# A change to a kernel

A Trainium2 kernel in raw Bass. Each change is traced through the code before it is run; then its result is given, and at the end why.

## The inputs

From the reference program:

~~~python
kernel_name = 'mk_decoder_postln_d1_seqx_r8_126d8b'
~~~

The reference program's inputs, by name, type and shape:

~~~text
x: float32 [4, 512, 128]
ctx_768: float32 [4, 154, 96]
L0_attn_W_in: float32 [128, 32]
L0_attn_b_in: float32 [32]
L0_attn_W_dt1: float32 [128, 64]
L0_attn_b_dt1: float32 [64]
L0_attn_W_dt2: float32 [64, 128]
L0_attn_b_dt2: float32 [128]
L0_attn_A: float32 [1, 1, 128, 16]
L0_attn_D: float32 [128]
L0_xattn_q_w: float32 [128, 128]
L0_xattn_q_b: float32 [128]
L0_xattn_kv_w: float32 [96, 256]
L0_xattn_kv_b: float32 [256]
L0_xattn_proj_w: float32 [128, 128]
L0_xattn_proj_b: float32 [128]
L0_ffn_router_w: float32 [128, 8]
L0_ffn_w_in: float32 [8, 128, 128]
L0_ffn_b_in: float32 [8, 128]
L0_ffn_w_out: float32 [8, 128, 128]
L0_ffn_b_out: float32 [8, 128]
~~~

## The kernel

This version passes the check below. Parts that the changes do not touch are left out, as marked.

~~~python
import concourse.bass as bass
from concourse import mybir
from contextlib import ExitStack
B, L, D, N, R = 4, 512, 128, 16, 64
HEADS, HD = 16, 8
MC, DC = 154, 96
MREM = MC - 128
MPAD = 32
E, NT = 8, L // 128
DT_MIN, DT_MAX, EPS = 1e-7, 1e6, 1e-5
SCALE = float(HD) ** -0.5
MAXROW = 96
KS = MAXROW + 3
def pack_layout():
    widths = [("w_in", 2 * N), ("w_dt1", R), ("w_dt2", D), ("A", N), ("D", 1), ("b_dt2", 1), ("b_dt1", 1),
              ("b_in", 1), ("eye3", E), ("ident", 128), ("centre", 128), ("iota", NT * E),
              ("q_w", D), ("q_b", 1), ("k_w", D), ("k_b", 1), ("v_w", D), ("v_b", D), ("p_w", D), ("p_b", 1),
              ("r_w", E), ("e_bin", E), ("e_bout", D), ("e_win", E * D), ("e_wout", E * D)]
    at, out = 0, {}
    for name, w in widths:
        out[name] = (at, w)
        at += w
    return out, at
ST_ITEMS = [(r, s) for r in range(4) for s in range(5)]
N_ST = len(ST_ITEMS)
N_BC = 4
N_ABAR = 8
N_GL = 3
MX_GROUPS = -(-HEADS // 3)
def plan():
    tasks = []
    def add(stage, at, engine, name, i=0):
        tasks.append((at, len(tasks), engine, stage, name, i))
    for q, at in enumerate((-30, 10, 24, 40)):
        for d, engine, name in (
                (0, "pe", "bc"), (0.5, "act", "bc"), (1, "sp", "bc"), (0.6, "pe", "z1"), (1, "act", "z1"), (2, "pe", "z2"),
                (3, "act", "z"), (4, "act", "softplus"), (16, "dve", "dt")):
            add(0, at + d, engine, name, q)
    scan_at = [2 + 3.4 * n for n in range(8)] + [32.5 + 3 * n for n in range(8)]
    add(1, -3, "dve", "cur")
    for n, t in enumerate(scan_at):
        ahead = scan_at[n - 2] if n >= 2 else -2 + 2 * n
        if n % 2 == 0:
            add(1, scan_at[n - 8] + 5 if n >= 8 else -4 + 0.1 * n, "sp", "bcast", n // 2)
        add(1, ahead, "pool", "u", n)
        add(1, 1.1 * n - 1 if n < 8 else max(ahead, 31), "act", "a_bar", n)
        add(1, t - 0.1 if n in (0, 8) else scan_at[n - 1] + 0.1, "dve", "bbar", n)
        add(1, t, "dve", "scan", n)
        add(1, t + 0.2, "dve", "hc", n)
        if n % 2:
            add(1, t + 1.5, "pool", "pair", n // 2)
            add(1, t + 3, "pe", "y", n // 2)
    add(1, 56, "dve", "s1")
    def norm(stage, k, at):
        for d, engine, name in ((0, "pe", "centre"), (1, "act", "square"), (1.7, "pe", "var"),
                                (2.7, "act", "rstd"), (4.2, "dve", "norm")):
            add(stage, at + d, engine, name, k)
    def parts(stage, at, what):
        for d, engine, name in ((0, "act", "first"), (0.7, "pool", "rest"), (2, "act", "second"), (2.7, "pool", "third")):
            add(stage, at + d, engine, name, what)
    add(1, 46, "pool", "ctx")
    add(1, 51, "pe", "k")
    add(1, 51.5, "dve", "k")
    parts(1, 52, "k")
    norm(1, 0, 57)
    add(1, 61.4, "pe", "q")
    add(1, 62.4, "dve", "q")
    parts(1, 63, "q")
    for j in range(3):
        add(2, -1, "sp", "k_stack", j)
    for j in range(3):
        add(2, -0.9, "sp", "q_stack", j)
    add(2, 1, "pe", "v")
    add(2, 7.2, "dve", "v")
    add(2, 3, "act", "res")
    for g in range(NT * MX_GROUPS):
        add(2, 1.5 + 0.87 * g, "pe", "mx", g)
        add(2, 2 + 0.87 * g, "dve", "mx", g)
    add(2, 23, "pe", "mt")
    add(2, 23.5, "dve", "mt")
    parts(2, 24, "m")
    for j, name in enumerate(("first", "second", "third")):
        add(2, (24.8, 26.8, 28)[j], "sp", name, "m")
    for j in range(N_ST):
        at = 31 + 1.5 * j
        add(2, at, "pe", "st", j)
        add(2, at + 0.5, "act", "p", j)
        add(2, at + 1.8, "pe", "pv", j)
    for g, at in ((0, 48), (1, 64)):
        add(2, at, "act", "rden", g)
        add(2, at + 1, "dve", "o", g)
    add(2, 65.5, "pe", "proj")
    add(2, 66.5, "dve", "s2")
    norm(3, 1, 0)
    add(3, 5.8, "pe", "logits")
    add(3, 6.3, "dve", "logits")
    add(3, 6.6, "act", "router_exp")
    add(3, 7.1, "dve", "router")
    add(3, 10.3, "pe", "wt")
    add(3, 10.8, "act", "w_first")
    add(3, 11.5, "pool", "w_rest")
    add(3, 12.8, "act", "w_second")
    add(3, 13.4, "dve", "w_third")
    add(3, 7.6, "act", "gelu_table")
    for e in range(E):
        up = (6.2, 8.5, 11)[e] if e < 3 else 14.2 + 2.2 * (e - 3)
        gate = 14.5 + 2.2 * e
        add(3, up, "pe", "up", e)
        add(3, up + 0.8, "act", "gelu", e)
        add(3, gate - 0.4, "pe", "gate", e)
        add(3, gate, "dve", "gate", e)
        add(3, gate + 0.8, "pe", "down", e)
    add(3, 31.6, "dve", "s3")
    add(3, 30.5, "act", "exp_table")
    norm(3, 2, 33)
    add(3, 38, "sp", "out")
    tasks.sort()
    return {e: [(stage, name, i) for _, _, f, stage, name, i in tasks if f == e] for e in ("pe", "act", "dve", "pool", "sp")}
PLAN = plan()
def decoder_block(nc, xT, ctxT, wpack, bc_dram, out):
    F32, BF16, U32 = mybir.dt.float32, mybir.dt.bfloat16, mybir.dt.uint32
    ALU, ACT, AX = mybir.AluOpType, mybir.ActivationFunctionType, mybir.AxisListType
    cols, WC = pack_layout()
    ctx = ExitStack()
    with ctx:
        def sb(name, shape, dt=F32):
            return ctx.enter_context(nc.sbuf_tensor(name, shape, dt))
        def sem(name):
            return ctx.enter_context(nc.semaphore(name))
        W = sb("W", [128, WC])
# ... lines 131 to 147 left out
        bbar = sb("bbar", [128, 2, L])
        hst = sb("hst", [128, 2, L])
        hc = sb("hc", [128, 4, L])
        hpair = sb("hpair", [128, 2, L])
# ... lines 152 to 154 left out
        res = sb("res", [128, L])
        rstd = [sb(f"rstd{k + 1}", [128, L]) for k in range(3)]
        ccur = sb("ccur", [DC, MC])
        kf = sb("kf", [128, MC])
        kr = sb("kr", [128, MC])
        kp = [sb(f"kp{j}", [128, 128 + MPAD], BF16) for j in range(3)]
        qf = sb("qf", [128, L])
        qr = zlog
        qp = [sb(f"qp{j}", [128, L], BF16) for j in range(3)]
        ks = sb("ks", [KS, HEADS, 128 + MPAD], BF16)
        qs = sb("qs", [KS, HEADS, L], BF16)
        vp = sb("vp", [128, HEADS * 128 + 64])
        vr = sb("vr", [128, 4 * 128 + 64])
        mx = sb("mx", [128, NT, HEADS])
        nmf = bcf[0:HEADS, 1, :]
        nmr = bcf[0:HEADS, 0, :]
        nmp = [sb(f"nmp{j}", [HEADS, L], BF16) for j in range(3)]
# ... lines 172 to 186 left out
        wT = z1[0:E, :]
        wr = z[0:E, :]
        wr2 = sb("wr2", [E, L], BF16)
        ws = sb("ws", [96, L], BF16)
        gl = sb("gl", [128, N_GL, L])
        def ps(name):
            return ctx.enter_context(nc.psum_tensor(name, [128, 512], F32))
        psY, psS0, psS1, psS2, psH0, psG, psU, psM = [ps(n) for n in ("psY", "psS0", "psS1", "psS2", "psH0", "psG", "psU", "psM")]
        psS, psH, psXc = [psS0, psS1, psS2], [psH0, psU], [psM, psU, psM]
        def w(name, rows=128, at=0, n=None):
            first, width = cols[name]
            return W[0:rows, first + at:first + at + (width if n is None else n)]
        ident = w("ident")
        def sems(names):
            return [sem(n) for n in names.split()]
        w1_loaded, w2_loaded, x0_loaded, xr_loaded, c_loaded, consts_set, sel_set, inv_done, zeroed, ones_set, stored = sems(
            "w1_loaded w2_loaded x0_loaded xr_loaded c_loaded consts_set sel_set inv_done zeroed ones_set stored")
        z1_mm, z1_done, z2_mm, z_done, zabs_done, zexp_done, zlog_done, dtr_done, dt_done = sems(
            "z1_mm z1_done z2_mm z_done zabs_done zexp_done zlog_done dtr_done dt_done")
        bc_mm, bcf_done = sems("bc_mm bcf_done")
        bc_stored = [sem(f"bc_stored{q}") for q in range(B)]
        cur_done, s1_done, pair_done, y_mm = sems("cur_done s1_done pair_done y_mm")
        bc_landed = [sem(f"bc_landed{k}") for k in range(N_BC)]
        a_done, u_done, bb_done, h_done, hc_done = sems("a_done u_done bb_done h_done hc_done")
        centre_mm, sq_done, var_mm, lnv_done, rstd_done, ln_done = [
            [sem(f"{n}{k}") for k in range(3)] for n in "centre_mm sq_done var_mm lnv_done rstd_done ln_done".split()]
        c_copied, v_mm, k_mm, res_done, kf_done, v_done, q_mm, qf_done = sems("c_copied v_mm k_mm res_done kf_done v_done q_mm qf_done")
        first, rest, second, third = [{w_: sem(f"{n}_{w_}") for w_ in "kqm"} for n in ("first", "rest", "second", "third")]
        k_stacked, q_stacked, m_stacked = sems("k_stacked q_stacked m_stacked")
        sc_mm, mx_done, mt_mm, nmf_done = sems("sc_mm mx_done mt_mm nmf_done")
# ... lines 217 to 220 left out
        wt_mm, w_first, w_rest, w_second, ws_done = sems("wt_mm w_first w_rest w_second ws_done")
        up_mm, wb_mm, g_done, gw_done, dn_mm, s3_done = sems("up_mm wb_mm g_done gw_done dn_mm s3_done")
        N_MX = NT * MX_GROUPS
        def nth(batch, i=0, per_batch=1):
            return batch * per_batch + i + 1
        def wait_earlier(eng, what, batch, i, per_batch, lag):
            value = batch * per_batch + i + 1 - lag
            if not isinstance(batch, int) or value > 0:
                eng.wait_ge(what, value)
        def landed(p, k):
            return 16 * (p * (N // 2 // N_BC) + k // N_BC + 1)
        def run_steps(walk, fori):
            walk(0, None, None)
            walk(1, 0, None)
            with fori(0, B - 2) as c:
                walk(c + 2, c + 1, c)
            walk(None, B - 1, B - 2)
            walk(None, None, B - 1)
        def step_tasks(engine, p, b, c):
            batch = {0: p if isinstance(p, int) and p == 0 else None, 1: p, 2: b, 3: c}
            return [(name, i, batch[stage]) for stage, name, i in PLAN[engine] if batch[stage] is not None]
        block = ctx.enter_context(nc.Block())
        @block.sync
        def _(sp):
            split = cols["q_w"][0]
            sp.dma_start(W[:, 0:split], wpack[:, 0:split]).then_inc(w1_loaded, 16)
            sp.dma_start(xall[:, 0, :], xT[:, 0, :]).then_inc(x0_loaded, 16)
            sp.dma_start(xall[:, 1:B, :], xT[:, 1:B, :]).then_inc(xr_loaded, 16)
            sp.dma_start(call[:, :, :], ctxT).then_inc(c_loaded, 16)
            sp.dma_start(W[:, split:WC], wpack[:, split:WC]).then_inc(w2_loaded, 16)
            sp.wait_ge(ones_set, 17)
            parts_of = {"first": first, "second": second, "third": third}
            def walk(p, b, c):
                for t, i, batch in step_tasks("sp", p, b, c):
                    if t == "bc":
                        sp.wait_ge(bcf_done, nth(i))
                        sp.dma_start(bc_dram[i, :, :].rearrange("k (r t) -> (k r) t", t=L), bcf[:, i % 2, :]).then_inc(bc_stored[i], 16)
                    elif t == "bcast":
                        if isinstance(p, int) and i == 0:
                            sp.wait_ge(bc_stored[p], 16)
                        wait_earlier(sp, hc_done, p, 2 * i + 1, N, 2 * N_BC)
                        sp.dma_start(bcb[:, i % N_BC, :, :].rearrange("q r t -> q (r t)"),
                                     bc_dram[bass.ds(p, 1), i, :].to_broadcast([128, 4 * L])).then_inc(bc_landed[i % N_BC], 16)
                    elif t == "out":
                        sp.wait_ge(ln_done[2], nth(c))
                        sp.dma_start(out[bass.ds(c, 1), :, :], x3[:, bass.ds(c, 1), :]).then_inc(stored, 16)
                    elif t == "k_stack":
                        sp.wait_ge(third["k"], nth(batch))
                        if c is not None:
                            sp.wait_ge(st_mm, nth(c, N_ST - 1, N_ST))
                        for k in range(3):
                            row = (k * 3 + i) * HD
                            sp.dma_start(ks[row:row + HD, :, :], kp[i][:, :]).then_inc(k_stacked, 16)
                    elif t == "q_stack":
                        sp.wait_ge(third["q"], nth(batch))
                        for j in range(3):
                            row = (i * 3 + j) * HD
                            sp.dma_start(qs[row:row + HD, :, :], qp[i][:, :]).then_inc(q_stacked, 16)
                    elif i == "m":
                        j = ("first", "second", "third").index(t)
                        sp.wait_ge(parts_of[t]["m"], nth(batch))
                        sp.dma_start(qs[MAXROW + j:MAXROW + j + 1, :, :], nmp[j][:, :]).then_inc(m_stacked, 16)
                    else:
                        assert False, t
            run_steps(walk, sp.Fori)
            sp.wait_ge(stored, 16 * B)
        @block.gpsimd
        def _(pool):
            pool.memset(consts[:, 0:1], EPS).then_inc(consts_set, 1)
            pool.memset(consts[:, 1:2], 1.0).then_inc(consts_set, 1)
            pool.memset(mean_w[:, :], 1.0 / D).then_inc(consts_set, 1)
            pool.wait_ge(w1_loaded, 16)
            pool.tensor_copy(sel[:, :, :], w("eye3", 96).unsqueeze(2).to_broadcast([96, E, 128])).then_inc(sel_set, 1)
            whole_of = {"k": (kf[:, :], kr[:, :], [t[:, 0:MC] for t in kp], kf_done),
                        "q": (qf[:, :], qr[:, :], [t[:, :] for t in qp], qf_done),
                        "m": (nmf, nmr, [t[:, :] for t in nmp], nmf_done)}
            def walk(p, b, c):
                for t, i, batch in step_tasks("pool", p, b, c):
                    if t == "u":
                        if i == 0:
                            pool.wait_ge(cur_done, nth(p))
                        wait_earlier(pool, bb_done, p, i, N, 4)
                        k, r = divmod(i, 2)
                        pool.wait_ge(bc_landed[k % N_BC], landed(p, k))
                        pool.tensor_tensor(ub[:, i % 4, :], bcb[:, k % N_BC, r, :], xcur[:, :], ALU.mult).then_inc(u_done, 1)
                    elif t == "pair":
                        pool.wait_ge(hc_done, nth(p, 2 * i + 1, N))
                        wait_earlier(pool, y_mm, p, i, N // 2, 2)
                        pool.tensor_tensor(hpair[:, i % 2, :], hc[:, 2 * i % 4, :], hc[:, (2 * i + 1) % 4, :],
                                           ALU.add).then_inc(pair_done, 1)
                    elif t == "ctx":
                        pool.wait_ge(c_loaded, 16)
                        if b is not None:
                            pool.wait_ge(v_mm, nth(b))
                        pool.tensor_copy(ccur[:, :], call[:, bass.ds(p, 1), :]).then_inc(c_copied, 1)
                    elif t == "rest":
                        whole, left, parts, whole_done = whole_of[i]
                        pool.wait_ge(first[i], nth(batch))
                        pool.tensor_tensor(left, whole, parts[0], ALU.subtract).then_inc(rest[i], 1)
                    elif t == "third":
                        whole, left, parts, whole_done = whole_of[i]
                        pool.wait_ge(second[i], nth(batch))
                        pool.tensor_tensor(parts[2], left, parts[1], ALU.subtract).then_inc(third[i], 1)
                    elif t == "w_rest":
                        pool.wait_ge(w_first, nth(c))
                        pool.tensor_tensor(wr, wT, ws[0:E, :], ALU.subtract).then_inc(w_rest, 1)
                    else:
                        assert False, t
            run_steps(walk, pool.Fori)
        @block.scalar
        def _(act):
            eps, one = consts[:, 0:1], consts[:, 1:2]
# ... lines 333 to 335 left out
            nc.scalar.preload_act_table_set("natural_log_exp_and_others")
            act.wait_ge(w1_loaded, 16)
            act.wait_ge(consts_set, 3)
            def walk(p, b, c):
                if p is None or not isinstance(p, int) or p:
                    nc.scalar.preload_act_table_set("natural_log_exp_and_others")
                for t, i, batch in step_tasks("act", p, b, c):
# ... lines 343 to 361 left out
                    elif t == "a_bar":
                        if i == 0:
                            act.wait_ge(cur_done, nth(p))
                        wait_earlier(act, h_done, p, i, N, N_ABAR)
                        nc.scalar.activation(abar[:, i % N_ABAR, :], dt[:, :], ACT.Exp, scale=w("A", at=i, n=1)).then_inc(a_done, 1)
                    elif t == "square":
                        act.wait_ge(centre_mm[i], nth(batch))
                        nc.scalar.activation(rstd[i][:, :], psXc[i][:, :], ACT.Square).then_inc(sq_done[i], 1)
                    elif t == "rstd":
                        act.wait_ge(var_mm[i], nth(batch))
                        nc.scalar.activation(rstd[i][:, :], psG[:, :], ACT.Ln, bias=eps).then_inc(lnv_done[i], 1)
                        act.wait_ge(lnv_done[i], nth(batch))
                        nc.scalar.activation(rstd[i][:, :], rstd[i][:, :], ACT.Exp, scale=-0.5).then_inc(rstd_done[i], 1)
                    elif t == "first":
                        whole, left, parts, whole_done = whole_of[i]
                        if i == "k":
                            act.wait_ge(zeroed, 6)
                        if b is not None and i != "m":
                            act.wait_ge({"k": k_stacked, "q": q_stacked}[i], nth(b, 143, 144))
                        act.wait_ge(whole_done, nth(batch))
                        nc.scalar.copy(parts[0], whole).then_inc(first[i], 1)
                    elif t == "second":
                        whole, left, parts, whole_done = whole_of[i]
                        act.wait_ge(rest[i], nth(batch))
                        nc.scalar.copy(parts[1], left).then_inc(second[i], 1)
                    elif t == "p":
                        act.wait_ge(st_mm, nth(b, i, N_ST))
                        if i >= 3:
                            act.wait_ge(pv_mm, nth(b, i - 3, N_ST))
                        nc.scalar.activation(pt[:, i % 3, :], psS[i % 3][:, :], ACT.Exp).then_inc(p_done, 1)
                    elif t == "res":
                        if c is not None:
                            act.wait_ge(s2_done, nth(c))
                        nc.scalar.activation(res[:, :], x1[:, :], ACT.Identity, bias=w("p_b")).then_inc(res_done, 1)
                    elif t == "rden":
                        act.wait_ge(pv_mm, nth(b, (i + 1) * N_ST // 2 - 1, N_ST))
                        nc.scalar.activation(rden[:, i, :], psH[i][64:128, :], ACT.Ln).then_inc(lden_done, 1)
                        act.wait_ge(lden_done, nth(b, i, 2))
# ... lines 400 to 407 left out
                    elif t == "w_second":
                        act.wait_ge(w_rest, nth(c))
                        nc.scalar.copy(ws[32:32 + E, :], wr)
                        nc.scalar.copy(wr2[:, :], wr).then_inc(w_second, 1)
                    elif t == "gelu_table":
                        nc.scalar.preload_act_table(ACT.Gelu_apprx_tanh)
# ... lines 414 to 422 left out
                        assert False, t
            run_steps(walk, act.Fori)
        @block.vector
        def _(dve):
            nc.vector.memset(ks[:, :, :].rearrange("p h m -> p (h m)").bitcast(U32), 0).then_inc(zeroed, 1)
            nc.vector.memset(vr[:, :], 0.0).then_inc(zeroed, 1)
            nc.vector.memset(ws[:, :].bitcast(U32), 0).then_inc(zeroed, 1)
            for t in kp:
                nc.vector.memset(t[:, :].bitcast(U32), 0).then_inc(zeroed, 1)
            nc.vector.memset(vp[:, :], 0.0).then_inc(zeroed, 1)
            nc.vector.memset(qs[64:96, :, :].rearrange("p h m -> p (h m)").bitcast(U32), 0).then_inc(zeroed, 1)
            dve.wait_ge(zeroed, 8)
            nc.vector.memset(ks[MAXROW:KS, :, 0:MC], 1.0).then_inc(ones_set, 1)
            def every_136(tile, rows, at, n):
                if n == 1:
                    return tile[rows, at:at + HD].rearrange("p (h c) -> p h c", c=HD)
                return tile[rows, at:at + n * 136].rearrange("p (h c) -> p h c", c=136)[:, :, 0:HD]
            everything = slice(0, 128)
# ... lines 441 to 443 left out
            for j in range(4):
                for r in range(4):
                    o = r * 128 + (r % 2) * 32 + j * HD + 64
                    nc.vector.memset(vr[32 * j:32 * j + MREM, o:o + HD], 1.0).then_inc(ones_set, 1)
            dve.wait_ge(w1_loaded, 16)
            nc.vector.reciprocal(rA[:, :], w("A")).then_inc(inv_done, 1)
            nc.vector.tensor_scalar(onepD[:, :], w("D"), 1.0, None, ALU.add).then_inc(inv_done, 1)
            dve.wait_ge(inv_done, 2)
            def per_tile(ap):
                return ap.unsqueeze(2).to_broadcast([128, NT, E])
            def heads(ap):
                return ap.rearrange("p (h c) -> p h c", c=HD)
            def walk(p, b, c):
                for t, i, batch in step_tasks("dve", p, b, c):
                    if t == "dt":
                        dve.wait_ge(zlog_done, nth(i))
                        nc.vector.scalar_tensor_tensor(out=dtall[:, i, :], in0=z[:, :], scalar=0.0, in1=zlog[:, :],
                                                       op0=ALU.max, op1=ALU.add).then_inc(dtr_done, 1)
                        dve.wait_ge(dtr_done, nth(i))
                        nc.vector.tensor_scalar(dtall[:, i, :], dtall[:, i, :], DT_MIN, DT_MAX, ALU.max, ALU.min).then_inc(dt_done, 1)
                    elif t == "cur":
                        if isinstance(p, int):
                            dve.wait_ge(xr_loaded if p else x0_loaded, 16)
                            dve.wait_ge(dt_done, nth(p))
                        wait_earlier(dve, s1_done, p, 0, 1, 1)
                        nc.vector.tensor_copy(dt[:, :], dtall[:, bass.ds(p, 1), :])
                        nc.vector.tensor_copy(xcur[:, :], xall[:, bass.ds(p, 1), :]).then_inc(cur_done, 1)
                    elif t == "bbar":
                        dve.wait_ge(u_done, nth(p, i, N))
# ... lines 473 to 479 left out
                    elif t == "hc":
                        dve.wait_ge(h_done, nth(p, i, N))
                        k, r = divmod(i, 2)
                        dve.wait_ge(bc_landed[k % N_BC], landed(p, k))
                        wait_earlier(dve, pair_done, p, i // 2, N // 2, 2)
                        nc.vector.scalar_tensor_tensor(out=hc[:, i % 4, :], in0=hst[:, i % 2, :], scalar=rA[:, i:i + 1],
                                                       in1=bcb[:, k % N_BC, 2 + r, :], op0=ALU.mult, op1=ALU.mult).then_inc(hc_done, 1)
                    elif t == "s1":
                        dve.wait_ge(y_mm, nth(p, N // 2 - 1, N // 2))
                        nc.vector.scalar_tensor_tensor(out=lnin[0][:, :], in0=xcur[:, :], scalar=onepD[:, :], in1=psY[:, :],
                                                       op0=ALU.mult, op1=ALU.add).then_inc(s1_done, 1)
                    elif t == "norm":
                        dve.wait_ge(rstd_done[i], nth(batch))
                        if i == 0 and b is not None:
                            dve.wait_ge(res_done, nth(b))
                        dst = (x1[:, :], x2[:, :], x3[:, bass.ds(batch, 1), :])[i]
                        nc.vector.tensor_tensor(dst, psXc[i][:, :], rstd[i][:, :], ALU.mult).then_inc(ln_done[i], 1)
                    elif t == "k":
                        dve.wait_ge(k_mm, nth(batch))
                        nc.vector.tensor_scalar(kf[:, :], psG[:, 0:MC], w("k_b"), None, ALU.add).then_inc(kf_done, 1)
                    elif t == "v":
                        dve.wait_ge(v_mm, nth(b))
                        if c is not None:
                            dve.wait_ge(pv_mm, nth(c, N_ST - 1, N_ST))
                        for g in range(2):
                            for n, i0 in ((7, 0), (1, 7)):
# ... lines 506 to 562 left out
                        dve.wait_ge(mk_done, nth(c))
                        nc.vector.tensor_tensor(mks[:, :, :], mk[:, 0, :, :], mk[:, 1, :, :], ALU.add).then_inc(mks_done, 1)
                        dve.wait_ge(mks_done, nth(c))
                        nc.vector.tensor_tensor(wgt[:, :, :], mks[:, :, :], pe_[:, :, :], ALU.mult).then_inc(wgt_done, 1)
                        dve.wait_ge(wgt_done, nth(c))
                        nc.vector.tensor_tensor(wgn[:, :, :], wgt[:, :, :], per_tile(prs[:, :]), ALU.mult).then_inc(wgn_done, 1)
                    elif t == "w_third":
                        dve.wait_ge(w_second, nth(c))
                        nc.vector.tensor_tensor(ws[64:64 + E, :], wr, wr2[:, :], ALU.subtract).then_inc(ws_done, 1)
                    elif t == "gate":
                        dve.wait_ge(g_done, nth(c, i, E))
                        dve.wait_ge(wb_mm, nth(c, i, E))
                        nc.vector.tensor_tensor(gl[:, i % N_GL, :], gl[:, i % N_GL, :], psG[:, :], ALU.mult).then_inc(gw_done, 1)
# ... lines 576 to 582 left out
        def _(pe):
            mm = nc.tensor.matmul
            pe.wait_ge(w1_loaded, 16)
            pe.wait_ge(sel_set, 1)
            pe.wait_ge(consts_set, 3)
            def walk(p, b, c):
                for t, i, batch in step_tasks("pe", p, b, c):
                    if t == "z1":
                        pe.wait_ge(xr_loaded if i else x0_loaded, 16)
                        wait_earlier(pe, z_done, i, 0, 1, 1)
                        mm(psM[0:R, :], w("w_dt1"), xall[:, i, :], start=True, stop=True).then_inc(z1_mm, 1)
                    elif t == "z2":
                        pe.wait_ge(z1_done, nth(i))
                        mm(psM[:, :], w("w_dt2", R), z1[:, :], start=True, stop=True).then_inc(z2_mm, 1)
                    elif t == "bc":
                        pe.wait_ge(xr_loaded if i else x0_loaded, 16)
                        wait_earlier(pe, bcf_done, i, 0, 1, 1)
                        mm(psS2[0:2 * N, :], w("w_in"), xall[:, i, :], start=True, stop=True).then_inc(bc_mm, 1)
                    elif t == "y":
                        pe.wait_ge(pair_done, nth(p, i, N // 2))
                        if i == 0:
                            wait_earlier(pe, s1_done, p, 0, 1, 1)
                        mm(psY[:, :], ident, hpair[:, i % 2, :], start=(i == 0), stop=(i == N // 2 - 1)).then_inc(y_mm, 1)
                    elif t == "centre":
                        pe.wait_ge((s1_done, s2_done, s3_done)[i], nth(batch))
                        if i == 0:
                            if c is not None:
                                pe.wait_ge(ln_done[2], nth(c))
                            elif p:
                                pe.wait_ge(qf_done, p)
                            else:
                                pe.wait_ge(z_done, B)
                        mm(psXc[i][:, :], w("centre"), lnin[i][:, :], start=True, stop=True).then_inc(centre_mm[i], 1)
                    elif t == "var":
                        pe.wait_ge(sq_done[i], nth(batch))
                        if i == 0:
                            pe.wait_ge(kf_done, nth(p))
                        if i == 1:
                            if b is not None:
                                pe.wait_ge(lnv_done[0], nth(b))
                            else:
                                pe.wait_ge(lnv_done[2], c)
                        mm(psG[:, :], mean_w[:, :], rstd[i][:, :], start=True, stop=True).then_inc(var_mm[i], 1)
                    elif t == "k":
                        pe.wait_ge(w2_loaded, 16)
# ... lines 628 to 630 left out
                        elif p:
                            pe.wait_ge(lnv_done[0], p)
                        mm(psG[:, 0:MC], w("k_w", DC), ccur[:, :], start=True, stop=True).then_inc(k_mm, 1)
                    elif t == "v":
                        if c is not None:
# ... lines 636 to 640 left out
                    elif t == "q":
                        pe.wait_ge(ln_done[0], nth(p))
                        mm(psM[:, :], w("q_w"), x1[:, :], start=True, stop=True).then_inc(q_mm, 1)
                    elif t == "mx":
                        tile, g = divmod(i, MX_GROUPS)
                        if i == 0:
                            pe.wait_ge(zeroed, 8)
                            pe.wait_ge(q_stacked, nth(b, 143, 144))
                            pe.wait_ge(k_stacked, nth(b, 143, 144))
                            if c is not None:
                                pe.wait_ge(p_done, nth(c, N_ST - 1, N_ST))
                            else:
                                pe.wait_ge(bcf_done, B)
# ... lines 654 to 660 left out
                    elif t == "mt":
                        pe.wait_ge(mx_done, nth(b, N_MX - 1, N_MX))
                        pe.wait_ge(v_done, nth(b))
                        for tile in range(NT):
                            nc.tensor.transpose(psH[0][0:HEADS, tile * 128:(tile + 1) * 128], mx[:, tile, :], ident).then_inc(mt_mm, 1)
                    elif t == "st":
                        r, s = ST_ITEMS[i]
# ... lines 668 to 727 left out
def kernel(**inputs):
# ... lines 729 to 735 left out
    def put(name, a):
        first, n = cols[name]
        pack[0:a.shape[0], first:first + n] = a
# ... lines 739 to 749 left out
    put("eye3", _np.tile(_np.eye(32, dtype=_np.float32)[:, 0:E], (3, 1)))
    put("centre", _np.eye(D, dtype=_np.float32) - _np.float32(1 / D))
    put("ident", _np.eye(128, dtype=_np.float32))
    put("iota", _np.tile(_np.arange(E, dtype=_np.float32), (128, NT)))
# ... lines 754 to 758 left out
    put("v_b", _np.tile(kv_b[D:2 * D].reshape(1, D), (128, 1)))
# ... lines 760 to 772 left out
    args = [nc.dram_tensor(n, a.shape, _mybir.dt.from_np(a.dtype), kind="ExternalInput").ap() for n, a in arrays.items()]
    args.append(nc.dram_tensor("bc_rows", (B, N // 2, 4 * L), _mybir.dt.float32, kind="Internal").ap())
    args.append(nc.dram_tensor("out_T", (B, D, L), _mybir.dt.float32, kind="ExternalOutput").ap())
# ... lines 776 to 779 left out
~~~

## The check

Each version is built for the chip and then run in the instruction-level simulator with its race detector on. The run must end, and the outputs must be finite and agree with the reference within bounds. A version can fail by a data race, a semaphore race, a deadlock, NaN or inf, wrong values, a read of memory that it has not written, or a refusal by the build. The simulator fills memory that was never written with NaN and refuses most reads of bytes that still belong to an earlier tile.

## Change 1, to the kernel above

~~~diff
--- before.py
+++ after.py
@@ -27,70 +27,79 @@
 N_ABAR = 8
 N_GL = 3
 MX_GROUPS = -(-HEADS // 3)
+DT_AT, DT_LAG = (-30, 10, 24, 40), 16
+SCAN_AT = (2, 5.4, 9, 12, 15.5, 19, 22.5, 26, 32.5, 35.5, 38.5, 41.5, 44.5, 47.5, 50.5, 53.5)
+U_LAG, ABAR_LAG, PAIR_LAG, Y_LAG = 0, 1.1, 1.5, 4
+S1_AT, K_AT, Q_AT = 58, 50, 63
+V_AT, RES_AT = 9, 5
+MX_AT, MX_STEP, MT_AT = 1.5, 0.87, 23
+ST_AT, ST_STEP, PV_LAG, O_LAG = 31, 1.5, 1.8, 0
+GATE_AT, GATE_STEP, DOWN_LAG, LN2_LAG = 14.5, 2.2, 0.8, 2.5
 def plan():
     tasks = []
     def add(stage, at, engine, name, i=0):
         tasks.append((at, len(tasks), engine, stage, name, i))
-    for q, at in enumerate((-30, 10, 24, 40)):
+    for q, at in enumerate(DT_AT):
         for d, engine, name in (
                 (0, "pe", "bc"), (0.5, "act", "bc"), (1, "sp", "bc"), (0.6, "pe", "z1"), (1, "act", "z1"), (2, "pe", "z2"),
-                (3, "act", "z"), (4, "act", "softplus"), (16, "dve", "dt")):
+                (3, "act", "z"), (4, "act", "softplus"), (DT_LAG, "dve", "dt")):
             add(0, at + d, engine, name, q)
-    scan_at = [2 + 3.4 * n for n in range(8)] + [32.5 + 3 * n for n in range(8)]
     add(1, -3, "dve", "cur")
-    for n, t in enumerate(scan_at):
-        ahead = scan_at[n - 2] if n >= 2 else -2 + 2 * n
+    for n, t in enumerate(SCAN_AT):
+        ahead = SCAN_AT[n - 2] if n >= 2 else -2 + 2 * n
         if n % 2 == 0:
-            add(1, scan_at[n - 8] + 5 if n >= 8 else -4 + 0.1 * n, "sp", "bcast", n // 2)
-        add(1, ahead, "pool", "u", n)
-        add(1, 1.1 * n - 1 if n < 8 else max(ahead, 31), "act", "a_bar", n)
-        add(1, t - 0.1 if n in (0, 8) else scan_at[n - 1] + 0.1, "dve", "bbar", n)
+            add(1, SCAN_AT[n - 8] + 5 if n >= 8 else -4 + 0.1 * n, "sp", "bcast", n // 2)
+        add(1, ahead + U_LAG, "pool", "u", n)
+        add(1, ABAR_LAG * n - 1 if n < 8 else max(ahead, SCAN_AT[8] - 1.5), "act", "a_bar", n)
+        add(1, t - 0.1 if n in (0, 8) else SCAN_AT[n - 1] + 0.1, "dve", "bbar", n)
         add(1, t, "dve", "scan", n)
         add(1, t + 0.2, "dve", "hc", n)
         if n % 2:
-            add(1, t + 1.5, "pool", "pair", n // 2)
-            add(1, t + 3, "pe", "y", n // 2)
-    add(1, 56, "dve", "s1")
+            add(1, t + PAIR_LAG, "pool", "pair", n // 2)
+        if n % 4 == 3:
+            add(1, t + Y_LAG, "pe", "y", n // 4)
+    add(1, S1_AT, "dve", "s1")
     def norm(stage, k, at):
         for d, engine, name in ((0, "pe", "centre"), (1, "act", "square"), (1.7, "pe", "var"),
                                 (2.7, "act", "rstd"), (4.2, "dve", "norm")):
             add(stage, at + d, engine, name, k)
-    def parts(stage, at, what):
-        for d, engine, name in ((0, "act", "first"), (0.7, "pool", "rest"), (2, "act", "second"), (2.7, "pool", "third")):
+    def parts(stage, at, what, subtract):
+        for d, engine, name in ((0, "act", "first"), (0.7, subtract, "rest"), (1.7, "act", "second"), (2.4, subtract, "third")):
             add(stage, at + d, engine, name, what)
-    add(1, 46, "pool", "ctx")
-    add(1, 51, "pe", "k")
-    add(1, 51.5, "dve", "k")
-    parts(1, 52, "k")
-    norm(1, 0, 57)
-    add(1, 61.4, "pe", "q")
-    add(1, 62.4, "dve", "q")
-    parts(1, 63, "q")
+    add(1, K_AT - 4, "pool", "ctx")
+    add(1, K_AT, "pe", "k")
+    add(1, K_AT + 0.5, "dve", "k")
+    parts(1, K_AT + 1, "k", "pool")
+    norm(1, 0, S1_AT + 0.7)
+    add(1, Q_AT, "pe", "q")
+    add(1, Q_AT + 1, "dve", "q")
+    parts(1, Q_AT + 1.6, "q", "pool")
     for j in range(3):
         add(2, -1, "sp", "k_stack", j)
     for j in range(3):
         add(2, -0.9, "sp", "q_stack", j)
-    add(2, 1, "pe", "v")
-    add(2, 7.2, "dve", "v")
-    add(2, 3, "act", "res")
+    add(2, V_AT - 2, "pe", "v")
+    add(2, V_AT, "dve", "v")
+    add(2, RES_AT, "act", "res")
     for g in range(NT * MX_GROUPS):
-        add(2, 1.5 + 0.87 * g, "pe", "mx", g)
-        add(2, 2 + 0.87 * g, "dve", "mx", g)
-    add(2, 23, "pe", "mt")
-    add(2, 23.5, "dve", "mt")
-    parts(2, 24, "m")
+        add(2, MX_AT + MX_STEP * g, "pe", "mx", g)
+        add(2, MX_AT + 0.5 + MX_STEP * g, "dve", "mx", g)
+    add(2, MT_AT, "pe", "mt")
+    add(2, MT_AT + 0.5, "dve", "mt")
+    parts(2, MT_AT + 1, "m", "dve")
     for j, name in enumerate(("first", "second", "third")):
-        add(2, (24.8, 26.8, 28)[j], "sp", name, "m")
+        add(2, MT_AT + (1.8, 3.6, 4.5)[j], "sp", name, "m")
     for j in range(N_ST):
-        at = 31 + 1.5 * j
+        at = ST_AT + ST_STEP * j
         add(2, at, "pe", "st", j)
         add(2, at + 0.5, "act", "p", j)
-        add(2, at + 1.8, "pe", "pv", j)
-    for g, at in ((0, 48), (1, 64)):
+        add(2, at + PV_LAG, "pe", "pv", j)
+    end = ST_AT + ST_STEP * N_ST + 2
+    for g, at in ((0, ST_AT + ST_STEP * 10 + 1.5 + O_LAG), (1, end)):
         add(2, at, "act", "rden", g)
         add(2, at + 1, "dve", "o", g)
-    add(2, 65.5, "pe", "proj")
-    add(2, 66.5, "dve", "s2")
+    add(2, end + 1.5, "pe", "proj")
+    add(2, end + 2.5, "dve", "s2")
     norm(3, 1, 0)
     add(3, 5.8, "pe", "logits")
     add(3, 6.3, "dve", "logits")
@@ -98,22 +107,23 @@
     add(3, 7.1, "dve", "router")
     add(3, 10.3, "pe", "wt")
     add(3, 10.8, "act", "w_first")
-    add(3, 11.5, "pool", "w_rest")
+    add(3, 11.5, "dve", "w_rest")
     add(3, 12.8, "act", "w_second")
     add(3, 13.4, "dve", "w_third")
     add(3, 7.6, "act", "gelu_table")
     for e in range(E):
-        up = (6.2, 8.5, 11)[e] if e < 3 else 14.2 + 2.2 * (e - 3)
-        gate = 14.5 + 2.2 * e
+        up = (6.2, 8.5, 11)[e] if e < 3 else GATE_AT + GATE_STEP * (e - 3)
+        gate = GATE_AT + GATE_STEP * e
         add(3, up, "pe", "up", e)
         add(3, up + 0.8, "act", "gelu", e)
         add(3, gate - 0.4, "pe", "gate", e)
         add(3, gate, "dve", "gate", e)
-        add(3, gate + 0.8, "pe", "down", e)
-    add(3, 31.6, "dve", "s3")
-    add(3, 30.5, "act", "exp_table")
-    norm(3, 2, 33)
-    add(3, 38, "sp", "out")
+        add(3, gate + DOWN_LAG, "pe", "down", e)
+    end = GATE_AT + GATE_STEP * 7
+    add(3, end + 1.6, "dve", "s3")
+    add(3, end, "act", "exp_table")
+    norm(3, 2, end + LN2_LAG)
+    add(3, end + LN2_LAG + 5, "sp", "out")
     tasks.sort()
     return {e: [(stage, name, i) for _, _, f, stage, name, i in tasks if f == e] for e in ("pe", "act", "dve", "pool", "sp")}
 PLAN = plan()
@@ -199,13 +209,13 @@
         ident = w("ident")
         def sems(names):
             return [sem(n) for n in names.split()]
-        w1_loaded, w2_loaded, x0_loaded, xr_loaded, c_loaded, consts_set, sel_set, inv_done, zeroed, ones_set, stored = sems(
-            "w1_loaded w2_loaded x0_loaded xr_loaded c_loaded consts_set sel_set inv_done zeroed ones_set stored")
+        w1_loaded, w2_loaded, x0_loaded, xr_loaded, c_loaded, consts_set, sel_set, inv_done, zeroed, parts_zeroed, q_zeroed, ones_set, stored = sems(
+            "w1_loaded w2_loaded x0_loaded xr_loaded c_loaded consts_set sel_set inv_done zeroed parts_zeroed q_zeroed ones_set stored")
         z1_mm, z1_done, z2_mm, z_done, zabs_done, zexp_done, zlog_done, dtr_done, dt_done = sems(
             "z1_mm z1_done z2_mm z_done zabs_done zexp_done zlog_done dtr_done dt_done")
         bc_mm, bcf_done = sems("bc_mm bcf_done")
         bc_stored = [sem(f"bc_stored{q}") for q in range(B)]
-        cur_done, s1_done, pair_done, y_mm = sems("cur_done s1_done pair_done y_mm")
+        cur_done, s1_done, pair_done, quad_done, y_mm = sems("cur_done s1_done pair_done quad_done y_mm")
         bc_landed = [sem(f"bc_landed{k}") for k in range(N_BC)]
         a_done, u_done, bb_done, h_done, hc_done = sems("a_done u_done bb_done h_done hc_done")
         centre_mm, sq_done, var_mm, lnv_done, rstd_done, ln_done = [
@@ -248,7 +258,6 @@
             sp.dma_start(xall[:, 1:B, :], xT[:, 1:B, :]).then_inc(xr_loaded, 16)
             sp.dma_start(call[:, :, :], ctxT).then_inc(c_loaded, 16)
             sp.dma_start(W[:, split:WC], wpack[:, split:WC]).then_inc(w2_loaded, 16)
-            sp.wait_ge(ones_set, 17)
             parts_of = {"first": first, "second": second, "third": third}
             def walk(p, b, c):
                 for t, i, batch in step_tasks("sp", p, b, c):
@@ -265,6 +274,9 @@
                         sp.wait_ge(ln_done[2], nth(c))
                         sp.dma_start(out[bass.ds(c, 1), :, :], x3[:, bass.ds(c, 1), :]).then_inc(stored, 16)
                     elif t == "k_stack":
+                        if isinstance(b, int) and b == 0 and i == 0:
+                            sp.wait_ge(ones_set, 17)
+                            sp.wait_ge(q_zeroed, 1)
                         sp.wait_ge(third["k"], nth(batch))
                         if c is not None:
                             sp.wait_ge(st_mm, nth(c, N_ST - 1, N_ST))
@@ -289,6 +301,11 @@
             pool.memset(consts[:, 0:1], EPS).then_inc(consts_set, 1)
             pool.memset(consts[:, 1:2], 1.0).then_inc(consts_set, 1)
             pool.memset(mean_w[:, :], 1.0 / D).then_inc(consts_set, 1)
+            for t in kp + [ws]:
+                pool.memset(t[:, :].bitcast(U32), 0).then_inc(parts_zeroed, 1)
+            pool.wait_ge(parts_zeroed, 4)
+            pool.memset(qs[64:96, :, :].rearrange("p h m -> p (h m)").bitcast(U32), 0).then_inc(q_zeroed, 1)
+            pool.wait_ge(q_zeroed, 1)
             pool.wait_ge(w1_loaded, 16)
             pool.tensor_copy(sel[:, :, :], w("eye3", 96).unsqueeze(2).to_broadcast([96, E, 128])).then_inc(sel_set, 1)
             whole_of = {"k": (kf[:, :], kr[:, :], [t[:, 0:MC] for t in kp], kf_done),
@@ -305,9 +322,13 @@
                         pool.tensor_tensor(ub[:, i % 4, :], bcb[:, k % N_BC, r, :], xcur[:, :], ALU.mult).then_inc(u_done, 1)
                     elif t == "pair":
                         pool.wait_ge(hc_done, nth(p, 2 * i + 1, N))
-                        wait_earlier(pool, y_mm, p, i, N // 2, 2)
+                        if i % 2 == 0:
+                            wait_earlier(pool, y_mm, p, i // 2, N // 4, 1)
                         pool.tensor_tensor(hpair[:, i % 2, :], hc[:, 2 * i % 4, :], hc[:, (2 * i + 1) % 4, :],
                                            ALU.add).then_inc(pair_done, 1)
+                        if i % 2:
+                            pool.wait_ge(pair_done, nth(p, i, N // 2))
+                            pool.tensor_tensor(hpair[:, 0, :], hpair[:, 0, :], hpair[:, 1, :], ALU.add).then_inc(quad_done, 1)
                     elif t == "ctx":
                         pool.wait_ge(c_loaded, 16)
                         if b is not None:
@@ -321,9 +342,6 @@
                         whole, left, parts, whole_done = whole_of[i]
                         pool.wait_ge(second[i], nth(batch))
                         pool.tensor_tensor(parts[2], left, parts[1], ALU.subtract).then_inc(third[i], 1)
-                    elif t == "w_rest":
-                        pool.wait_ge(w_first, nth(c))
-                        pool.tensor_tensor(wr, wT, ws[0:E, :], ALU.subtract).then_inc(w_rest, 1)
                     else:
                         assert False, t
             run_steps(walk, pool.Fori)
@@ -375,7 +393,7 @@
                     elif t == "first":
                         whole, left, parts, whole_done = whole_of[i]
                         if i == "k":
-                            act.wait_ge(zeroed, 6)
+                            act.wait_ge(parts_zeroed, 4)
                         if b is not None and i != "m":
                             act.wait_ge({"k": k_stacked, "q": q_stacked}[i], nth(b, 143, 144))
                         act.wait_ge(whole_done, nth(batch))
@@ -426,12 +444,8 @@
         def _(dve):
             nc.vector.memset(ks[:, :, :].rearrange("p h m -> p (h m)").bitcast(U32), 0).then_inc(zeroed, 1)
             nc.vector.memset(vr[:, :], 0.0).then_inc(zeroed, 1)
-            nc.vector.memset(ws[:, :].bitcast(U32), 0).then_inc(zeroed, 1)
-            for t in kp:
-                nc.vector.memset(t[:, :].bitcast(U32), 0).then_inc(zeroed, 1)
             nc.vector.memset(vp[:, :], 0.0).then_inc(zeroed, 1)
-            nc.vector.memset(qs[64:96, :, :].rearrange("p h m -> p (h m)").bitcast(U32), 0).then_inc(zeroed, 1)
-            dve.wait_ge(zeroed, 8)
+            dve.wait_ge(zeroed, 3)
             nc.vector.memset(ks[MAXROW:KS, :, 0:MC], 1.0).then_inc(ones_set, 1)
             def every_136(tile, rows, at, n):
                 if n == 1:
@@ -449,6 +463,9 @@
             nc.vector.reciprocal(rA[:, :], w("A")).then_inc(inv_done, 1)
             nc.vector.tensor_scalar(onepD[:, :], w("D"), 1.0, None, ALU.add).then_inc(inv_done, 1)
             dve.wait_ge(inv_done, 2)
+            whole_of = {"k": (kf[:, :], kr[:, :], [t[:, 0:MC] for t in kp], kf_done),
+                        "q": (qf[:, :], qr[:, :], [t[:, :] for t in qp], qf_done),
+                        "m": (nmf, nmr, [t[:, :] for t in nmp], nmf_done)}
             def per_tile(ap):
                 return ap.unsqueeze(2).to_broadcast([128, NT, E])
             def heads(ap):
@@ -485,7 +502,7 @@
                         nc.vector.scalar_tensor_tensor(out=hc[:, i % 4, :], in0=hst[:, i % 2, :], scalar=rA[:, i:i + 1],
                                                        in1=bcb[:, k % N_BC, 2 + r, :], op0=ALU.mult, op1=ALU.mult).then_inc(hc_done, 1)
                     elif t == "s1":
-                        dve.wait_ge(y_mm, nth(p, N // 2 - 1, N // 2))
+                        dve.wait_ge(y_mm, nth(p, N // 4 - 1, N // 4))
                         nc.vector.scalar_tensor_tensor(out=lnin[0][:, :], in0=xcur[:, :], scalar=onepD[:, :], in1=psY[:, :],
                                                        op0=ALU.mult, op1=ALU.add).then_inc(s1_done, 1)
                     elif t == "norm":
@@ -566,6 +583,17 @@
                         nc.vector.tensor_tensor(wgt[:, :, :], mks[:, :, :], pe_[:, :, :], ALU.mult).then_inc(wgt_done, 1)
                         dve.wait_ge(wgt_done, nth(c))
                         nc.vector.tensor_tensor(wgn[:, :, :], wgt[:, :, :], per_tile(prs[:, :]), ALU.mult).then_inc(wgn_done, 1)
+                    elif t == "rest":
+                        whole, left, parts, whole_done = whole_of[i]
+                        dve.wait_ge(first[i], nth(batch))
+                        nc.vector.tensor_tensor(left, whole, parts[0], ALU.subtract).then_inc(rest[i], 1)
+                    elif t == "third":
+                        whole, left, parts, whole_done = whole_of[i]
+                        dve.wait_ge(second[i], nth(batch))
+                        nc.vector.tensor_tensor(parts[2], left, parts[1], ALU.subtract).then_inc(third[i], 1)
+                    elif t == "w_rest":
+                        dve.wait_ge(w_first, nth(c))
+                        nc.vector.tensor_tensor(wr, wT, ws[0:E, :], ALU.subtract).then_inc(w_rest, 1)
                     elif t == "w_third":
                         dve.wait_ge(w_second, nth(c))
                         nc.vector.tensor_tensor(ws[64:64 + E, :], wr, wr2[:, :], ALU.subtract).then_inc(ws_done, 1)
@@ -599,10 +627,10 @@
                         wait_earlier(pe, bcf_done, i, 0, 1, 1)
                         mm(psS2[0:2 * N, :], w("w_in"), xall[:, i, :], start=True, stop=True).then_inc(bc_mm, 1)
                     elif t == "y":
-                        pe.wait_ge(pair_done, nth(p, i, N // 2))
+                        pe.wait_ge(quad_done, nth(p, i, N // 4))
                         if i == 0:
                             wait_earlier(pe, s1_done, p, 0, 1, 1)
-                        mm(psY[:, :], ident, hpair[:, i % 2, :], start=(i == 0), stop=(i == N // 2 - 1)).then_inc(y_mm, 1)
+                        mm(psY[:, :], ident, hpair[:, 0, :], start=(i == 0), stop=(i == N // 4 - 1)).then_inc(y_mm, 1)
                     elif t == "centre":
                         pe.wait_ge((s1_done, s2_done, s3_done)[i], nth(batch))
                         if i == 0:
@@ -644,7 +672,7 @@
                     elif t == "mx":
                         tile, g = divmod(i, MX_GROUPS)
                         if i == 0:
-                            pe.wait_ge(zeroed, 8)
+                            pe.wait_ge(q_zeroed, 1)
                             pe.wait_ge(q_stacked, nth(b, 143, 144))
                             pe.wait_ge(k_stacked, nth(b, 143, 144))
                             if c is not None:
~~~

### Trace

1. Hunks in order.
 - `plan()`: constants replace literals. `y` becomes four tasks, n = 3, 7, 11, 15, at t+4. `s1` goes to 58, `k` to 50, `q` to 63, `v` to PE 7 and DVE 9, `res` to 5. `m` rest and third, and `w_rest`, go to DVE. The tails of stages 2 and 3 shift.
 - Semaphores: `parts_zeroed`, `q_zeroed` and `quad_done` are new.
 - SP: the `ones_set` wait moves to the first `k_stack`, joined by `q_zeroed`.
 - Pool: zeroes `kp`, `ws` and `qs[64:96]`; the pair task gains a quad add in `hpair[:, 0]`; it loses `w_rest`.
 - ACT: `first` for k waits `parts_zeroed` 4.
 - DVE: the memsets leave, the `zeroed` wait is 3, `whole_of` and the rest/third/w_rest branches arrive, `s1` waits on four y counts per batch.
 - PE: `y` reads `hpair[:, 0]` after `quad_done`; `mx` waits `q_zeroed` instead of `zeroed` 8.

2. The quad buffer. Batch 0: pair 0 writes slot 0 without a wait (value 0+0+1-1 = 0). Pair 1 writes slot 1, then `pool.wait_ge(pair_done, nth(p, i, N // 2))` is 2. Both pairs have completed, and the quad adds into slot 0 and raises `quad_done` to 1. y 0 waits for 1. Pair 2 waits `y_mm` ≥ 0*4+1+1-1 = 1, so the read of slot 0 has ended.
 Does pair 3 overwrite slot 1 while quad 0 reads it? Pair 2's wait on y 0 implies quad 0 completed. For p = 1, pair 0 waits `y_mm` ≥ 4, which is y 3 of batch 0. Last batch, pair 6: 12+3 = 15, which is y 2 of that batch. The in-place add is elementwise with each core on its own partitions, so it has no cross-core hazard.

3. The sum in psY. y runs i = 0..3 with `start=(i == 0)` and `stop=(i == N // 4 - 1)`. Four quads cover all 16 states. `s1` waits nth(p, 3, 4) = 4p+4, and y 0 of the next batch waits `s1_done`. The sum is complete and the bank is guarded.

4. `hc` slots. hc i waits `pair_done` ≥ 8p + i//2 - 1. hc 4 needs pair 0, which read slots 0 and 1; hc 6 needs pair 1. `pair_done` still counts eight per batch, because the quad has its own semaphore. No count shifts.

5. Can the new Pool wait close a cycle? Pair 2 sits at 19+1.5 = 20.5 and y 0 at 12+4 = 16. y 0 needs quad 0 at 13.5. Pair 4 at 37 needs y 1 at 30; pair 6 at 49 needs y 2 at 45.5; y 3 at 57.5 needs pair 7 at 55; `s1` is at 58. On DVE, hc 8 (32.7) needs pair 2, hc 12 (44.7) needs pair 4, and hc 14 (50.7) needs pair 5 at 43. Every edge goes forward in plan time, so in-order queues make progress.

6. Other moved times. `bcast` 4 to 7 are at 7, 14, 20.5 and 27.5, and wait for hc 1, 3, 5 and 7 at 5.6, 12.2, 19.2 and 26.2. The SP tie at 27.5 goes to `bcast`, added first; neither entry waits on the other, and `third` m finishes on DVE at 26.4. `rden` 0 at 47.5 needs pv 9 at 46.3; `rden` 1 at 63 needs pv 19 at 61.3. norm 0: centre 58.7, var 60.4, norm 62.9, then `q` at 63 waits `ln_done[0]`. `kf_done` at 50.5 comes before var 0. Up 3 is at 14.5, after gate 0 on PE at 14.1 as before, and gelu 3 at 15.3 meets down 0 at 15.3 on another engine. The last gelu is at 24.1, before `exp_table` at 29.9, and a_bar 8 is at 31. No backward edge appears in printed lines.

7. The later `v`. The pe body of `v` is left out. `mt` waits `v_done` before it writes `psH[0]`, at 23, well after DVE `v` at 9. `ctx` waits `v_mm` before replacing `ccur`, at 46. DVE `v` waits `v_mm` from PE 7, before which PE has only mx 0..6, centre, var, logits and up 0. Nothing among these needs DVE `v`. Bank guards in the hidden lines cannot be judged.

8. `parts_zeroed`. Three `kp` and `ws` make 4. ACT `first` k waits 4 before writing `kp[0]`; `kp[1]` follows on the same queue, and `kp[2]` is written by Pool after its own wait of 4. ACT writes `ws` in stage 3, later on the queue that already waited. DVE `w_third` comes after `w_second`. PE use of `ws` is in hidden lines, but `ws_done` carries the same chain.

9. `zeroed` and `ks`. Increments are now ks, vr, vp = 3, and `dve.wait_ge(zeroed, 3)` matches. Does PE lose its view of the `ks` zeros and ones? SP waits `ones_set` 17 before the first k DMA. `ones_set` follows `zeroed` 3, and PE waits `k_stacked` 144. That closes it. The ones into `vp` and `vr` are ordered before DVE `v` too: mx 0 on DVE comes earlier and hangs on `k_stacked`. Any `zeroed` wait in hidden lines is unknown.

10. `qs[64:96]`. Pool zeroes it; `q_stack` DMAs overwrite rows 64..71. The condition `isinstance(b, int) and b == 0 and i == 0` holds in walk(1, 0, None), and `k_stack` at -1 precedes `q_stack` at -0.9 on SP. So `q_zeroed` 1 comes before those DMAs, and PE waits it directly. Rows 72..95 are zeros when read.

11. Without the early SP wait, the `bc` stores wait `bcf_done`, and the broadcasts touch `bcb`. None of the moved memsets names those buffers.

12. Subtractions on DVE. m: `nmf` and `nmp[0]` start at partition 0, as do `wT`, `ws[0:E]` and `wr`. The quadrant hang in the Trainium skill's VectorE page needs two SBUF inputs in different quadrants, so it does not apply. `rest` waits `first`, `third` waits `second`, and `second` waits `rest`, so both same-engine read-after-writes pass through a semaphore. For `nmp[2]` reuse, DVE has first taken this batch's `mt` data from PE, whose st wait on `m_stacked` is in a hidden part. `wr` is overwritten a batch later, after `w_third` waited `w_second`.
 Order: `w_first` 10.8, `w_rest` 11.5, `w_second` 12.8, `w_third` 13.4; m first 24, rest 24.7, second 25.7, third 26.4. No block.

13. `whole_of` in DVE names `kf`, `qr`, `nmf` and `nmr`, all defined. `first`, `rest`, `second` and `third` come from the outer scope; whether hidden DVE lines rebind them cannot be seen. Pool keeps k and q entries, which its plan still issues.

14. Weighing. The riskiest new access is the quad's in-place write of `hpair[:, 0]`, closed by `wait_earlier(pool, y_mm, p, i // 2, N // 4, 1)` with the `pair_done` wait. The remaining doubt is bank guards and `zeroed` waits in left-out lines under the moved `v`. The forecast is a pass.

Verdict before the run: it passes the check (chance of passing: 83 in 100).

### Result

The version passed the check.

## Why change 1 passed

A near version failed with a data race:

~~~text
RaceCondition: Serialization hazard (Pool instruction with Q7 core 4 writing SBUF partitions 64-79 then Pool instruction with Q7 core 0 writing SBUF partitions 64-79): the earlier instruction is Pool instruction #11 and engine Pool is only synchronized with Pool instructions through #4 when the current instruction issues; two Q7 cores both reading, or both writing, the same 16 SBUF partitions at the same time can corrupt data and hang the Pool engine (seen on trn2 hardware). Make the Pool engine wait for the earlier instruction's completion before it issues the current one.
Earlier instruction:
[cut]
~~~

From that version to this one:

~~~diff
--- before.py
+++ after.py
@@ -304,4 +304,5 @@
             for t in kp + [ws]:
                 pool.memset(t[:, :].bitcast(U32), 0).then_inc(parts_zeroed, 1)
+            pool.wait_ge(parts_zeroed, 4)
             pool.memset(qs[64:96, :, :].rearrange("p h m -> p (h m)").bitcast(U32), 0).then_inc(q_zeroed, 1)
             pool.wait_ge(q_zeroed, 1)
~~~

The easiest place to break is the run of zeroing memsets now on Pool. The `kp` tiles and `ws` start at partition 0, while `qs[64:96]` starts at 64. Pool counts its Q7 cores from the operand's start partition. In a `kp` or `ws` memset, partitions 64 to 79 belong to core 4; in the `qs` memset they belong to core 0. Without a wait, core 0 may begin while core 4 is still writing there.

`pool.wait_ge(parts_zeroed, 4)` closes this: the three `kp` memsets and the one of `ws` must complete first. The near version differs only by lacking it, and its message names core 4 then core 0 writing partitions 64-79. The message does not name the tile behind instruction #11; the last memset before, `ws`, is likely.

`pool.wait_ge(q_zeroed, 1)` does the same for the following copy into `sel`, which starts at 0 and covers 96 partitions (dropping it: not run). Before the change these memsets were issued by `nc.vector`, so no Q7 core took part.

The deciding rule comes from the message. The Trainium skill's GPSIMD page supports the base of it: consecutive Pool instructions are no barrier between cores.

On a chip. No chip run of this version is shown, and a pass in the simulator leaves that open.

The trace in hindsight. The forecast was right, but the trace missed the main risk. Steps 8 and 10 followed the moved memsets only to the later uses of the same tiles (on ACT, Pool, DVE, SP and PE); neither compared the start partitions 0 and 64 on Pool, and step 14 ranked the quad's in-place add as riskiest. Step 2 made the core check for `hpair` alone, where it holds.

The slot, semaphore and plan-time counts recount correctly, among them 15 for pair 6 of the last batch and 144 for nine DMAs of 16.

Steps 7, 9, 12 and 13 leaned on left-out lines: bank guards for the moved `v`, any hidden `zeroed` wait, the ones into `vp`, the st wait on `m_stacked`, and rebinding of names. The pass settles these for the simulator only.

To carry over. When memsets move to Pool, compare the start partitions of neighbouring Pool instructions: where they differ and the ranges overlap, look for a wait on the earlier one's completion between them, even if the tiles are different.
